# A change to a kernel

A Trainium2 kernel in raw Bass. Each change is traced through the code before it is run; then its result is given, and at the end why.

## The kernel

This version passes the check below. Parts that the changes do not touch are left out, as marked.

~~~python
from contextlib import ExitStack
import numpy as np
import concourse.bass as bass
from concourse import mybir
F32 = mybir.dt.float32
BF16 = mybir.dt.bfloat16
I32 = mybir.dt.int32
ALU = mybir.AluOpType
ACT = mybir.ActivationFunctionType
X = mybir.AxisListType.X
NB, T, C = 32, 112, 256
NH, DH = 16, 16
WINDOW = 128
assert T <= WINDOW
GB = 4
NG = NB // GB
# ... lines 17 to 20 left out
NE, NGRP, INTER, AINTER = 32, 16, 512, 128
HID = 128
NST = 6
TOKENS = NB * T
CAP = int(1.25 * TOKENS / NE)
HC = CAP // 2
ROW = C + NE
FIND = 8
FINDS = -(-CAP // FIND)
PAD = FIND * FINDS
HALF = PAD // 2
# ... lines 32 to 37 stand in the diff
WHOLE = "counts of up to 896 are whole in 16 bits"
WARM = 12
IDLE = {7: 24, 12: 7, 14: 2}
ABOVE = float(2 << DBITS)
KE = INTER // 128
KD = KE + 1
WE_COLS = 2 * 2 * INTER + KE * C
WA_COLS = 2 * 2 * AINTER + C
SCALE = 0.05
# ... lines 47 to 53 stand in the diff
TAB_FIRST = TAB["parity"].stop
def table():
    t = np.zeros((128, TAB_COLS), np.float32)
    t[:, TAB["ident"]] = np.eye(128)
    half = DH // 2
    freq = (1.0 / 10000.0 ** (np.arange(half, dtype=np.float32) / half)).astype(np.float32)
    ang = np.arange(T, dtype=np.float32)[None, :] * freq[:, None]
    row = np.arange(128)
    t[:, TAB["cos"]] = np.cos(ang)[row % half]
    t[:, TAB["sin"]] = np.sin(ang)[row % half] * np.where(row % DH < half, -1.0, 1.0)[:, None]
    q = np.arange(T)
    t[:T, TAB["causal"]] = np.where(q[None, :] > q[:, None], -1e30, 0.0)
# ... lines 66 to 74 stand in the diff
STEPS_OF = [4 ** (ROUNDS - 1 - r) for r in range(ROUNDS)]
BOUND_COLS = (CANDS + 1) * ROUNDS + CANDS + 1
SRT_COLS = BOUND_COLS + 4 * ROUNDS
def search_table():
    t = np.zeros((128, SRT_COLS), np.float32)
# ... lines 80 to 85 stand in the diff
        eng.wait_ge(sem, value)
class Plain:
    def __init__(self, sem):
        self.sem = sem
    def __call__(self, eng):
        eng.sem_inc(self.sem, 1)
class Chain:
    def __init__(self, eng, sem):
        self.eng, self.sem, self.base, self.n = eng, sem, 0, 0
    def __call__(self, ins, then=None):
# ... lines 96 to 98 left out
        if then:
            then(self.eng)
# ... lines 101 to 103 left out
    def leave(self, trips):
        assert self.n == self.per_trip, (self.sem, self.n, self.per_trip)
        self.base, self.n = self.outer + trips * self.per_trip, 0
FRONT = [(0, "K", 0), (2, "K", 1), (3, "V", 0), (4, "X", 0), (5, "X", 1), (6, "Q", 0), (8, "Q", 1), (11, "V", 1)]
FRONT_FIRST = [(0, "K", 0), (2, "K", 1), (4, "X", 0), (5, "X", 1), (6, "Q", 0), (7, "Q", 1), (9, "V", 0), (10, "V", 1)]
ROTATE_FIRST = (1, 4, 7, 8)
WARM_FIRST = {("K", 1): 12, ("X", 1): 1}
# ... lines 111 to 122 left out
XF_STATS = {10: ("mean", "min"), 12: ("max", "zeros")}
SIZES = 9
LOGITS = {1: (0, 1), 3: (2, 3), 7: (4, 5), 20: (6,)}
EARLY_ROWS = (slice(0, 16), slice(16, 24), slice(24, 28))
# ... lines 127 to 133 left out
def at_step(s, lag, front, own, prev):
    found = []
# ... lines 136 to 161 left out
def program(nc, d, ctx):
    def sb(name, shape, dt=F32):
        return ctx.enter_context(nc.sbuf_tensor(name, shape, dt))
    def sem(name):
        return ctx.enter_context(nc.semaphore(name))
    tab = sb("tab", [128, TAB_COLS])
# ... lines 168 to 173 left out
    spare = sb("spare", [128, 2])
    r2t = sb("r2t", [HID, NE])
    slot_row = sb("slot_row", [HC, 2, NE], I32)
    pairs = [ctx.enter_context(nc.psum_tensor(f"pair{i}", [128, 2, 512], F32)) for i in range(2)]
    banks = [pairs[i // 2][:, i % 2, :] for i in range(4)]
# ... lines 179 to 182 left out
    def take(parts, shape, dt=F32):
        n = int(np.prod(shape))
        words = n if dt in (F32, I32) else (n + 1) // 2
        a = arena[:, used[0]:used[0] + words]
        used[0] += words
        assert used[0] <= ARENA, used[0]
        a = a if dt == F32 else a.bitcast(dt)
        names = "abcd"[:len(shape)]
        if len(shape) > 1:
            a = a.rearrange(f"p ({' '.join(names)}) -> p {' '.join(names)}", **dict(zip(names, shape)))
        return a[0:parts]
    wq, wk, wv = (take(128, [2, C]) for _ in range(3))
    ctxt = [take(128, [2, NT]) for _ in range(2)]
# ... lines 196 to 198 left out
    proj = [take(128, [NT]) for _ in range(2)]
    prot = [take(128, [NT]) for _ in range(2)]
    assert NG % 2 == 0
# ... lines 202 to 213 left out
    mv1, mv2, mv3 = (take(T, [GB, 2]) for _ in range(3))
    rs1, rs2, tmp4 = (take(T, [GB]) for _ in range(3))
    bns = take(T, [GB, 6])
    kz = [take(128, [2, 2, T]) for _ in range(2)]
    vx = [take(T, [GB * NH // 2, 4, DH]) for _ in range(2)]
    nmx = [take(T, [2, HU]) for _ in range(2)]
    pr = [take(T, [HU, T]) for _ in range(2)]
    prt = [take(T, [HU, T]) for _ in range(4)]
    den = [take(T, [NH]) for _ in range(2)]
    rden, rdenx = take(T, [NH]), take(T, [C])
    rdent, attt = take(128, [2, T]), take(128, [2, T])
    x1 = [take(T, [GB, C]) for _ in range(2)]
# ... lines 226 to 233 left out
    prb, w0, w1 = (take(T, [NB, NE]) for _ in range(3))
    top8, key8 = (take(T, [NB, 8]) for _ in range(2))
    sc = take(T, [CHB, NCH, NE])
    sc_flat = sc.rearrange("p j c e -> p (j c e)")
    col = [take(T, [NB]) for _ in range(4)]
    assert used[0] <= free_early
    se = take(128, [CHB * T])
    F16 = mybir.dt.float16
    digit_bits = [take(128, [CHB * T], I32) for _ in range(DIGITS)]
    digit = [take(128, [CHB * T], F16) for _ in range(DIGITS)]
    live = [digit[0]] + [take(128, [CHB * T], F16) for _ in range(DIGITS - 1)]
    over = take(128, [CHB * T], F16)
    junk = [take(128, [CHB * T], F16) for _ in range(CANDS)]
    srt = take(128, [SRT_COLS])
    reached, scalar_cand = take(128, [CANDS + 1]), take(128, [2])
# ... lines 249 to 264 stand in the diff
    xet = [take(128, [2, CAP]) for _ in range(2)]
    th = [take(128, [CAP]) for _ in range(2)]
    gs = [take(128, [CAP]) for _ in range(2)]
    hh = [take(128, [KD, CAP]) for _ in range(2)]
    yt = [take(128, [2, CAP]) for _ in range(2)]
    yr = [take(HC, [2, C]) for _ in range(2)]
    fill = hpre[0:HC, 0:2 * ROW].rearrange("p (s c) -> p s c", s=2)
    zero = hpre[0:HC, 0:2 * C].rearrange("p (s c) -> p s c", s=2)
# ... lines 273 to 294 left out
    o_rows = d["out"][0:TOKENS, :].rearrange("(n p) c -> p n c", p=T)
    t_rows = d["rows"][0:TOKENS, :].rearrange("(n p) c -> p n c", p=T)
# ... lines 297 to 324 left out
    def keep_warm(times, weights, data, bank=BS[0]):
        for _ in range(times):
# ... lines 327 to 333 left out
    def load_expert(e, j):
        for i in range(PIECES):
            cols = slice(i * PIECE, (i + 1) * PIECE)
# ... lines 337 to 342 left out
        load_expert(2 * p + 1, 2 * slot + 1)
    s_lg, s_sub, s_e = sem("logits_ready"), sem("logits_shifted"), sem("exp_of_logits")
    s_dig, s_scr, s_set = sem("digits_in"), sem("scores_by_token"), sem("scores_turned")
# ... lines 346 to 351 stand in the diff
    EARLY = (NG - 1) * GB
    assert EARLY_ROWS[-1].stop == EARLY
    LATE = slice(EARLY, NB)
    def bound_at(r):
        at = r * (CANDS + 1) + CANDS
        return srt[:, at:at + 1]
    def ahead(r, first, n):
        at = BOUND_COLS + 4 * r + first
        return srt[:, at:at + n]
    def routing_scalar(act):
        def shifted_exp(rows, count):
            act.wait_ge(s_sub, count)
            nc.scalar.activation(w0[:, rows, :], w0[:, rows, :], ACT.Exp).then_inc(s_e, 1)
        attention_done(act)
        shifted_exp(LATE, len(EARLY_ROWS) + 1)
        for h in range(2):
            act.wait_ge(s_set, h + 1)
            nc.scalar.copy(se[:, h * GB * T:(h + 1) * GB * T], banks[2 + h][:, 0:GB * T]).then_inc(s_kept, 1)
        for k in range(DIGITS):
            for r in range(ROUNDS):
                act.wait_ge(s_cand, (ROUNDS + 1) * k + r + 1)
                signal(act, nc.scalar.activation(scalar_cand, ahead(r, 0, 2),
                                                 ACT.Identity, bias=bound_at(r)), s_sc, ROUNDS * k + r + 1)
                with nc.allow_low_precision(reason=WHOLE):
# ... lines 376 to 381 stand in the diff
            at = start + (b - rows.start) * NE
            last = nc.tensor.matmul(banks[bank][0:T, at:at + NE], hpre[:, b * T:(b + 1) * T], r2t[:],
                                    start=True, stop=True)
        last.then_inc(s_lg, 1)
    def routing_tensor(pe):
        attention_done(pe)
        logits(pe, LATE, BS[0])
        for j in range(CHB):
# ... lines 390 to 392 left out
                                       sc_flat[:, j * 128:(j + 1) * 128], ident[0:T, 0:T])
            if j % GB == GB - 1:
                last.then_inc(s_set, 1)
# ... lines 396 to 416 stand in the diff
        n = rows.stop - rows.start
        dve.wait_ge(s_lg, count)
        lg = banks[bank][0:T, start:start + n * NE].rearrange("p (b e) -> p b e", e=NE)
        link(nc.vector.tensor_reduce(col[0][:, rows], lg, X, ALU.max))
        link(nc.vector.tensor_tensor(w0[:, rows, :], lg, over_e(col[0][:, rows]), ALU.subtract))
        dve.sem_inc(s_sub, 1)
    def choose(dve, link, rows, part, count):
        n = rows.stop - rows.start
        c = [a[:, rows] for a in col]
        p, u, v = (a[:, rows, :] for a in (prb, w0, w1))
        second = lambda a: over_e(a[:, rows, 1])
        if part == 0:
            dve.wait_ge(s_e, count)
            link(nc.vector.tensor_reduce(c[1], u, X, ALU.add))
            link(nc.vector.reciprocal(c[2], c[1]))
        elif part == 1:
            link(nc.vector.tensor_tensor(p, u, over_e(c[2]), ALU.mult))
        elif part in (2, 6):
            values, out = (prb, top8) if part == 2 else (w0, key8)
            for b in range(rows.start, rows.stop):
                last = nc.vector.max(out[:, b, :], values[:, b, :])
            link(last)
        elif part == 3:
            link(nc.vector.tensor_tensor(v, p, second(top8), ALU.subtract))
        elif part == 4:
            link(nc.vector.scalar_tensor_tensor(u, v, 0.0, over_b(tab[0:T, TAB["rev"]], n), ALU.is_ge, ALU.mult))
        elif part == 5:
            link(nc.vector.scalar_tensor_tensor(u, v, 0.0, u, ALU.is_gt, ALU.add))
        elif part == 7:
            link(nc.vector.tensor_tensor(v, u, second(key8), ALU.is_ge))
        elif part == 8:
            for b in range(rows.start, rows.stop, min(n, CHB)):
                at = slice(b, b + min(n, CHB))
                first = b % CHB
                last = nc.vector.tensor_tensor(sc[:, first:first + min(n, CHB), b // CHB, :], prb[:, at, :], w1[:, at, :],
                                               ALU.mult)
            link(last)
    def token_weights(link, part):
        if part == 0:
            link(nc.vector.tensor_tensor(col[0], top8[:, :, 0], top8[:, :, 1], ALU.add))
        elif part == 1:
            link(nc.vector.reciprocal(col[3], col[0]))
        elif part == 2:
            link(nc.vector.tensor_scalar(col[3], col[3], gates[0:T, 2:3], None, ALU.mult))
        else:
            chunk = part - 3
            at = slice(chunk * CHB, (chunk + 1) * CHB)
# ... lines 464 to 475 stand in the diff
            choose(dve, link, LATE, part, len(EARLY_ROWS) + 1)
        dve.sem_inc(s_scr, 1)
        def take_digit(k, h):
            half_of = slice(h * GB * T, (h + 1) * GB * T)
            shift = DBITS * (DIGITS - 1 - k)
            link(nc.vector.tensor_scalar(digit_bits[k][:, half_of], se.bitcast(I32)[:, half_of], shift, (1 << DBITS) - 1,
                                         ALU.logical_shift_right, ALU.bitwise_and))
        def to_float(k, h):
            half_of = slice(h * GB * T, (h + 1) * GB * T)
            link(nc.vector.tensor_scalar(digit[k][:, half_of], digit_bits[k][:, half_of], 1.0, None, ALU.add))
        def beside(n):
            if n < 4 * (DIGITS - 1):
# ... lines 488 to 492 left out
            else:
                token_weights(link, n - 4 * (DIGITS - 1))
# ... lines 495 to 499 left out
        for k in range(DIGITS):
            if k:
                top = found[:, k - 1:k]
# ... lines 503 to 508 stand in the diff
                for j, n in ((0, CHB * T), (1, KEPT)):
                    with nc.allow_low_precision(reason=WHOLE):
                        last = nc.vector.scalar_tensor_tensor(junk[j][:, 0:n], live[k][:, 0:n],
                                                              bound_at(r),
                                                              ahead(r, 2 + j, 1).to_broadcast([128, n]), ALU.add, ALU.is_ge,
                                                              accum_out=cnt[:, j:j + 1])
                last.then_inc(s_cnt, 1)
                beside(ROUNDS * k + r)
                dve.wait_ge(s_tot, ROUNDS * k + r + 1)
                signal(dve, nc.vector.scalar_tensor_tensor(reached, banks[4][:, 0:CANDS + 1], 0.0,
                                                           srt[:, r * (CANDS + 1):(r + 1) * (CANDS + 1)],
# ... lines 520 to 570 stand in the diff
    s_gs = sem("gated")
    LAST = NE - 4
    def experts_sync(sp):
        with nc.sync.Fori(0, NE // 4 - 1) as i:
# ... lines 575 to 579 left out
    def experts_pool(pool):
# ... lines 581 to 583 left out
        def fetch(e, h):
            nc.gpsimd.indirect_dma_start(xr[e % 4][:, h, :], None, d["rows"], bass.IndirectOffsetOnAxis(
                ap=slot_row[:, h, e:e + 1], axis=0)).then_inc(s_xr[e % 4], 16)
        def add(e):
# ... lines 588 to 591 left out
            for h in range(2):
                if e == NE - 1 and h == 1:
                    pool.wait_ge(s_yr, NE + 1)
                nc.gpsimd.indirect_dma_start(d["out"], bass.IndirectOffsetOnAxis(
                    ap=slot_row[:, h, e:e + 1], axis=0), yr[e % 2][:, h, :], None,
                    compute_op=ALU.add).then_inc(s_added, 16)
        for h in range(2):
            pool.wait_ge(s_slot, h + 1)
            for e in range(4):
# ... lines 601 to 606 stand in the diff
        pool.wait_ge(s_added, 32 * NE)
    def experts_scalar(act):
        def rows_turned(e, j):
            act.wait_ge(s_xrt, e + 1)
            nc.scalar.copy(xet[j % 2].rearrange("p c t -> p (c t)"), banks[4][:, 0:2 * CAP]).then_inc(s_xet, 1)
        def expert(e, j, last):
            for k in range(KD):
                n, m = KD * e + k, KD * j + k
                act.wait_ge(s_up, n + 1)
                wait(act, s_gs, n - 1)
                nc.scalar.activation(th[m % 2], banks[m % 4][:, 0:CAP], ACT.Tanh, scale=0.5).then_inc(s_th, 1)
            if not last:
# ... lines 619 to 626 stand in the diff
        with nc.scalar.Fori(1, NE // 4 - 1) as i:
            for j in range(4):
                expert(4 * i + j, j, False)
        for j in range(4):
            expert(NE - 4 + j, j, j == 3)
    def experts_vector(dve, link):
        def turned(e, j, halves=False):
            dve.wait_ge(s_yw, e + 1)
            wait(dve, s_added, 32 * (e - 1))
            for h in range(2):
                last = nc.vector.tensor_scalar(yr[j % 2][:, h, :], banks[7][0:HC, h * C:(h + 1) * C],
# ... lines 638 to 644 stand in the diff
                n, m = KD * e + k, KD * j + k
                dve.wait_ge(s_th, n + 1)
                signal(dve, nc.vector.scalar_tensor_tensor(gs[m % 2], th[m % 2], 1.0, banks[m % 4][:, 0:CAP],
                                                           ALU.add, ALU.mult), s_gs, n + 1)
                if k == 0:
                    wait(dve, s_yt, e - 1)
                if k < KE:
                    nc.vector.tensor_tensor(hh[j % 2][:, k, :], gs[m % 2], banks[m % 4][:, CAP:2 * CAP],
                                            ALU.mult).then_inc(s_hh, 1)
                else:
# ... lines 655 to 663 stand in the diff
    def experts_tensor(pe):
        def turn_rows(e, j, loads):
            pe.wait_ge(s_xr[j], 32 * loads)
            wait(pe, s_xet, e)
            for c in range(2):
                for h in range(2):
                    last = nc.tensor.transpose(banks[4][:, c * CAP + h * HC:c * CAP + (h + 1) * HC],
                                               xr[j][:, h, c * 128:(c + 1) * 128], ident[0:HC, 0:HC])
            last.then_inc(s_xrt, 1)
        def up(e, j, k):
            n, m = KD * e + k, KD * j + k
            wait(pe, s_hh, n - 3)
            w, width, at = (we[j // 2][j % 2], INTER, k * 128) if k < KE else (wa[j // 2], AINTER, 0)
            for part in range(2):
                for c in range(2):
                    col0 = c * 2 * width + part * width + at
                    last = nc.tensor.matmul(banks[m % 4][:, part * CAP:(part + 1) * CAP], w[:, col0:col0 + 128],
                                            xet[j % 2][:, c, :], start=(c == 0), stop=(c == 1))
            last.then_inc(s_up, 1)
        def down(e, j, k):
            pe.wait_ge(s_hh, KD * e + k + 1)
            if k == 0:
# ... lines 686 to 698 stand in the diff
                                               yt[j % 2][:, o, h * HC:(h + 1) * HC], ident)
            last.then_inc(s_yw, 1)
        def four(i, loads, first, last_four):
            for j in range(4):
                e = 4 * i + j
                pe.wait_ge(w_sem[j], 16 * PIECES * loads)
                if j % 2 == 0:
                    pe.wait_ge(a_sem[j // 2], 16 * loads)
                pe.wait_ge(s_xet, e + 1)
                for k in range(KD):
                    up(e, j, k)
                    if k == 0 and not (first and j == 0):
                        turn_back(e - 1, (j - 1) % 4)
                    if k >= 2:
                        down(e, j, k - 2)
                if j < 3:
                    turn_rows(e + 1, j + 1, loads)
                elif not last_four:
                    turn_rows(e + 1, 0, loads + 1)
                down(e, j, KD - 2)
# ... lines 719 to 727 stand in the diff
    @block.sync
    def _(sp):
        nc.sync.dma_start(ctxt[0], d["ctx"][0]).then_inc(s_ctx[0], 16)
        nc.sync.dma_start(xin, x_rows[:, 0:GB, :]).then_inc(s_xin, 16)
# ... lines 732 to 734 left out
        def fill_slots():
            sp.wait_ge(s_filled, 1)
            nc.sync.dma_start(d["rows"][TOKENS:TOKENS + CAP, :].rearrange("(s p) c -> p s c", p=HC),
                              fill).then_inc(s_fo, 16)
            nc.sync.dma_start(d["out"][TOKENS:TOKENS + CAP, :].rearrange("(s p) c -> p s c", p=HC),
                              zero).then_inc(s_fo, 16)
        def group(g, par, front, own, prev, _=1):
# ... lines 742 to 760 left out
                wait(sp, s_ln2a, g)
                plain(sp)
                nc.sync.dma_start(t_rows[:, bass.ds(GB * (g - 1), GB), 0:C], xf).then_inc(s_xfc, 16)
        sp.sem_inc(s_xfc, 1)
# ... lines 765 to 770 stand in the diff
        experts_sync(sp)
    @block.gpsimd
    def _(pool):
        link = Chain(pool, s_pool)
        nc.gpsimd.memset(hpre[0:HC, 0:2 * ROW], 0.0).then_inc(s_filled, 1)
        nc.gpsimd.memset(half_pow[:, 0:4], -0.5)
        link(nc.gpsimd.memset(half_pow[:, 4:8], 0.5))
        def ln1_rstd(n):
            wait(pool, s_mv1, n + 1)
            plain(pool)
            link(nc.gpsimd.tensor_scalar(tmp4, mv1[:, :, 1], 1e-5, None, ALU.add))
            signal(pool, nc.gpsimd.tensor_tensor(rs1, tmp4, half_pow[:, 0:4], ALU.pow), s_rs1, n + 1)
        def add_bias(n, par):
# ... lines 784 to 787 left out
            for b in range(GB):
                last = nc.gpsimd.tensor_tensor(x1[par][:, b, :], xin[:, b, :], gbo, ALU.add)
            signal(pool, last, s_xb, n + 1)
        def rope(n, par, z):
            wait(pool, s_rot, 4 * n + z + 1)
            link(nc.gpsimd.tensor_tensor(prot[z % 2].rearrange("p (b t) -> p b t", b=GB),
                                         prot[z % 2].rearrange("p (b t) -> p b t", b=GB),
                                         tab[:, TAB["sin"]].unsqueeze(1).to_broadcast([128, GB, T]), ALU.mult))
# ... lines 796 to 801 left out
            signal(pool, nc.gpsimd.tensor_tensor(dst, pcos[z % 2], prot[z % 2], ALU.add), s_rope, 4 * n + z + 1)
        def spread(n, par, b):
# ... lines 804 to 806 left out
            signal(pool, nc.gpsimd.tensor_tensor(
                kz[b % 2], kt[par][:, :, b * T:(b + 1) * T].unsqueeze(2).to_broadcast([128, 2, 2, T]),
                tab[:, TAB["parity"]].unsqueeze(1).unsqueeze(3).to_broadcast([128, 2, 2, T]),
                ALU.mult), s_kz, GB * n + b + 1)
        def ln2_rstd(r):
            wait(pool, s_ln2, r + 1)
            plain(pool)
            link(nc.gpsimd.tensor_scalar(tmp4, mv2[:, :, 1], 1e-5, None, ALU.add))
            signal(pool, nc.gpsimd.tensor_tensor(rs2, tmp4, half_pow[:, 0:4], ALU.pow), s_rs2, r + 1)
        def router_stats(r):
            wait(pool, s_mean, r + 1)
            plain(pool)
            link(nc.gpsimd.tensor_scalar(tmp4, mv3[:, :, 1], float(C) / (C - 1), None, ALU.mult))
            link(nc.gpsimd.tensor_tensor(st[:, :, 1], tmp4, half_pow[:, 4:8], ALU.pow))
            link(nc.gpsimd.tensor_tensor(tmp4, mv3[:, :, 0], mv3[:, :, 0], ALU.mult))
            link(nc.gpsimd.tensor_tensor(tmp4, tmp4, mv3[:, :, 1], ALU.add), plain)
            link(nc.gpsimd.tensor_scalar(tmp4, tmp4, float(C), None, ALU.mult))
            signal(pool, nc.gpsimd.tensor_tensor(st[:, :, 4], tmp4, half_pow[:, 4:8], ALU.pow), s_st, r + 1)
        def group(g, par, front, own, prev, _=1):
# ... lines 826 to 854 left out
    def _(act):
# ... lines 856 to 858 left out
        nc.scalar.dma_start(tab[:, 0:TAB_FIRST], d["table"][:, 0:TAB_FIRST]).then_inc(s_tab, 16)
        nc.scalar.dma_start(gbo, d["bo"].partition_broadcast(T)).then_inc(s_bo, 16)
        nc.scalar.dma_start(bvb, d["bv"].partition_broadcast(T)).then_inc(s_const, 16)
        nc.scalar.dma_start(tab[:, TAB_FIRST:], d["table"][:, TAB_FIRST:]).then_inc(s_const, 16)
# ... lines 863 to 865 left out
        def item(q, par, kind, what, j, n, first, tail):
# ... lines 867 to 870 left out
            if what == "X":
# ... lines 872 to 876 left out
                act.sem_inc(s_mf[kind], 1)
            elif what in "KQ":
# ... lines 879 to 883 left out
                act.sem_inc(s_mf[kind], 1)
            elif what == "T":
# ... lines 886 to 888 left out
                act.sem_inc(s_mf[kind], 1)
            elif what == "S":
                nc.scalar.activation(stt, src[0:NST, 0:NT], ACT.Copy,
                                     scale=tab[0:NST, TAB["share"]]).then_inc(s_xft, 1)
                act.wait_ge(s_xft, 3 * q + 3)
                act.sem_inc(s_mf[kind], 1)
# ... lines 895 to 907 left out
        def group(g, par, front, own, prev, _=1):
            for s in range(STEPS):
# ... lines 910 to 916 left out
                if own:
# ... lines 918 to 922 left out
                    for j in range(HU):
                        h = head_of(k, j)
                        last = nc.scalar.activation(pr[s % 2][:, j, :], banks[BS[s % 4]][0:T, j * T:(j + 1) * T],
                                                    ACT.Exp, bias=nmx[s // 2 % 2][:, s % 2, j:j + 1],
                                                    accum_out=den[b % 2][:, h:h + 1])
# ... lines 928 to 945 left out
                if not front and step in RAISED:
                    h = RAISED.index(step)
                    act.wait_ge(s_sub, h + 1)
                    rows = EARLY_ROWS[h]
                    nc.scalar.activation(w0[:, rows, :], w0[:, rows, :], ACT.Exp).then_inc(s_e, 1)
# ... lines 951 to 956 left out
    def _(dve):
        link = Chain(dve, s_dve)
# ... lines 959 to 961 left out
        def ln1_stats(n):
# ... lines 963 to 970 left out
            dve.sem_inc(s_mv1, 1)
# ... lines 972 to 978 left out
        def rotate(n, z):
# ... lines 980 to 984 left out
            nc.vector.tensor_tensor(pcos[z % 2].rearrange("p (b t) -> p b t", b=GB),
                                    proj[z % 2].rearrange("p (b t) -> p b t", b=GB),
                                    tab[:, TAB["cos"]].unsqueeze(1).to_broadcast([128, GB, T]),
                                    ALU.mult).then_inc(s_rot, 1)
        def rotate_all(z):
# ... lines 990 to 996 left out
            dve.sem_inc(s_rot, 1)
            link(nc.vector.tensor_tensor(by_batch(prot[z % 2]), by_batch(prot[z % 2]), each("sin"), ALU.mult))
            nc.vector.tensor_tensor(qt[0][:, z - 2, :], pcos[z % 2], prot[z % 2], ALU.add).then_inc(s_rope, 1)
        def values(q, par, j, kind, n, bank):
# ... lines 1001 to 1009 left out
            dve.sem_inc(s_mf[kind], 1)
        def residual(q, par, b, kind, n):
# ... lines 1012 to 1016 left out
            dve.sem_inc(s_mf[kind], 1)
        def residual_stats(q, par, b):
# ... lines 1019 to 1025 left out
            if b == GB - 1:
                link(nc.vector.bn_stats(bns[:, b, :], x1[par][:, b, :]), plain)
                link(nc.vector.bn_aggr(mv2[:, b, :], bns[:, b, :]))
                dve.sem_inc(s_ln2, 1)
# ... lines 1030 to 1036 left out
        def xf_stats(r, part):
            if part == "mean":
# ... lines 1039 to 1044 left out
                dve.sem_inc(s_mean, 1)
# ... lines 1046 to 1048 left out
            elif part == "max":
                link(nc.vector.tensor_reduce(st[:, :, 3], xf, X, ALU.max))
                dve.sem_inc(s_mv3, 1)
            else:
                wait(dve, s_size, r + 1)
                for b in range(GB):
                    last = nc.vector.tensor_scalar(size[:, b, :], size[:, b, :], 1e-6, None, ALU.is_lt, ALU.add,
                                                   accum_out=st[:, b, 5:6])
                last.then_inc(s_zc, 1)
        def group(g, par, front, own, prev, _=1):
            for s in range(STEPS):
# ... lines 1060 to 1063 left out
                for back, u in unit_at(s, ATT, own, prev):
                    if u % NU == 0:
                        wait(dve, s_rdent, GB * (g - back) + u // NU + 1)
                        wait(dve, s_pv, GU // 2 * (g - back) + (u + NU) // 2)
                        nc.vector.tensor_tensor(attt.rearrange("p c t -> p (c t)"), banks[BO][:, 0:2 * T],
                                                rdent.rearrange("p c t -> p (c t)"), ALU.mult).then_inc(s_att, 1)
                if own and s % 2 == 0:
                    wait(dve, s_s, GU * g + s + 2)
                    nc.vector.tensor_reduce(nmx[s // 2 % 2], pairs[s // 2 % 2][0:T, :, 0:HU * T].rearrange(
                        "p u (h k) -> p u h k", h=HU), X, ALU.max, negate=True).then_inc(s_mx, 1)
# ... lines 1074 to 1111 left out
                if not front and step in SHIFTED:
                    h = SHIFTED.index(step)
                    rows = EARLY_ROWS[h]
                    shift_logits(dve, link, rows, BM[0], rows.stop // GB, rows.start // GB % GB * GB * NE)
                if not front:
                    for h, part in CHOOSE.get(step, ()):
                        choose(dve, link, EARLY_ROWS[h], part, h + 1)
                    if not own and s == STEPS - 1:
                        dve.sem_inc(s_scr, 1)
        dve.wait_ge(s_gate, 1)
        nc.vector.tensor_scalar(gates[:, 2:3], gates[:, 1:2], 0.5, None, ALU.mult).then_inc(s_setup, 1)
        dve.wait_ge(s_bqk, 16)
        nc.vector.tensor_scalar(bqk[:, 2:4], bqk[:, 2:4], DH ** -0.5, None, ALU.mult).then_inc(s_gate, 1)
        ln1_stats(0)
        dve.wait_ge(s_tab, 16)
        nc.vector.tensor_copy(identb, tab[0:T, TAB["ident"]][:, 0:T]).then_inc(s_setup, 1)
        nc.vector.tensor_copy(causalb, tab[0:T, TAB["causal"]]).then_inc(s_setup, 1)
        dve.wait_ge(s_bo, 16)
        nc.vector.tensor_scalar(gbo, gbo, gates[0:T, 0:1], None, ALU.mult).then_inc(s_gate, 1)
# ... lines 1131 to 1134 left out
    def _(pe):
# ... lines 1136 to 1138 left out
        def item(q, par, loads, kind, what, j, n, first, tail, between):
            out = banks[BM[n % 3 if first else kind]]
            wait(pe, s_mf[kind], n - 2 if first else FIRST[kind] + len(KINDS[kind]) * q + n)
            if what in "XT":
                rows = xn if what == "X" else xf
# ... lines 1144 to 1187 left out
        def scores(g, par, s):
# ... lines 1189 to 1197 left out
            for t in range(2):
                for i in range(2):
                    rows = slice(32 * (k + i), 32 * (k + i) + 32)
# ... lines 1201 to 1211 left out
        def weigh(q, par, u):
# ... lines 1213 to 1219 left out
            for j in range(HU):
                for i in range(2):
                    h = head_of(k + i, j)
                    rows = slice(32 * (k + i), 32 * (k + i) + 32)
# ... lines 1224 to 1234 left out
        def sums(g, own, prev, s):
# ... lines 1236 to 1246 left out
        def group(g, par, front, own, prev, loads=1):
            for s in range(STEPS):
                if own and s % 2 == 0:
                    scores(g, par, s)
# ... lines 1251 to 1255 left out
                for kind, back, what, j, n in at_step(s, 0, front, own, prev):
                    if front and not own and j == 0 and what in "XQV":
                        if what == "X":
                            pe.wait_ge(s_tab, 16)
                        elif what == "Q":
# ... lines 1261 to 1264 left out
                    item(g - back, (par + back) % 2, loads, kind, what, j, n, front and not own, not front and not own,
                         lambda: sums(g, own, prev, s))
# ... lines 1267 to 1271 left out
                if s != HIDDEN or not prev:
                    sums(g, own, prev, s)
# ... lines 1274 to 1286 left out
        pe.sem_inc(s_mf[2], FIRST[2])
        groups(nc.tensor.Fori, group)
        routing_tensor(pe)
        experts_tensor(pe)
def kernel(**inputs):
    import concourse.bacc as bacc
    from concourse.bass_utils import run_bass_kernel_spmd
    a = {n: np.asarray(v) for n, v in inputs.items()}
    halves = lambda w: np.ascontiguousarray(w.T.reshape(2, 128, -1).transpose(1, 0, 2))
    up = a["L0_ffn_w_up"].transpose(0, 2, 1).reshape(NE, 2, 128, 2 * INTER).transpose(0, 2, 1, 3).reshape(NE, 128, -1)
    down = a["L0_ffn_w_down"].transpose(0, 2, 1).reshape(NE, KE, 128, C).transpose(0, 2, 1, 3).reshape(NE, 128, -1)
    aup = a["L0_ffn_a_up"].transpose(0, 2, 1).reshape(NGRP, 2, 128, 2 * AINTER).transpose(0, 2, 1, 3)
    adown = a["L0_ffn_a_down"].transpose(0, 2, 1)
    r1 = a["L0_ffn_r1_w"]
    ctx_t = a["ctx_1024"][:, :T].transpose(2, 0, 1).reshape(2, 128, NG, NT).transpose(2, 1, 0, 3)
    arrays = {
# ... lines 1303 to 1309 stand in the diff
        "bv": a["L0_xattn_bv"], "bo": a["L0_xattn_bo"],
        "gates": np.concatenate([a["g_xattn"], a["g_ffn"]]),
        "r1t": halves(r1[:, :C]), "r1s": r1[:, C:].T, "r1b": a["L0_ffn_r1_b"].reshape(HID, 1),
        "r2t": a["L0_ffn_r2_w"].T,
        "w_experts": np.concatenate([up, down], axis=2),
        "w_adapters": np.concatenate([aup.reshape(NGRP, 128, -1), adown], axis=2),
    }
    arrays = {f"{n}_in": np.ascontiguousarray(v) for n, v in arrays.items()}
# ... lines 1318 to 1320 left out
    d["out"] = nc.dram_tensor("rows_out", (TOKENS + CAP, C), F32, kind="ExternalOutput").ap()
    d["rows"] = nc.dram_tensor("rows", (TOKENS + CAP, ROW), F32).ap()
    build(nc, d)
    r = run_bass_kernel_spmd(nc, [arrays], core_ids=[0])
    return r.results[0]["rows_out"][:TOKENS].reshape(NB, T, C)
~~~

## The check

Each version is built for the chip and then run in the instruction-level simulator with its race detector on. The run must end, and the outputs must be finite and agree with the reference within bounds. A version can fail by a data race, a semaphore race, a deadlock, NaN or inf, wrong values, a read of memory that it has not written, or a refusal by the build. The simulator fills memory that was never written with NaN and refuses most reads of bytes that still belong to an earlier tile. The race detector takes semaphore waits and drains, with what follows from them, as order. Queue order serves between TensorE's matmuls and transposes, except in the row-tile case below; on another engine it does not order a compute instruction's write after an earlier compute instruction's read, whatever the distance. It also counts as data races, when nothing orders them, two engines on one PSUM bank and 32-partition quadrant, reads included; two matmuls from different row tiles of one tiling mode into one bank and quadrant; and two Pool instructions in which different Q7 cores both read or both write the same 16 partitions, the cores being counted from each operand's start partition. A wait on an engine's compute instruction covers its earlier compute instructions. Most reads of SBUF or PSUM bytes last written under another tensor's name are refused, padding included.

## Change 1, to the kernel above

~~~diff
--- before.py
+++ after.py
@@ -32,6 +32,15 @@
 WAKE = 6
 assert HALF % FIND == 0 and HC <= HALF
 NCH, CHB = 4, NB // 4
+GE = 16
+LAST_ROUNDS = (11, 12)
+LISTS = NE // GE
+LCH = 128 // GE
+LB = NB // LCH
+LT = LB * T
+BESIDE = (1, 2, 3)
+LISTED = 8
+assert FINDS < len(BESIDE) * LISTED and LISTS == 2 and LISTED % 4 == 0
 DIGITS, DBITS, ROUNDS, CANDS = 3, 10, 5, 3
 TAKEN = 320
 KEPT = CHB * T - TAKEN
@@ -47,7 +56,7 @@
 TAB = {}
 _at = 0
 for _name, _n in (("ident", 128), ("cos", T), ("sin", T), ("causal", T), ("parity", 2),
-                  ("rev", NE), ("chunk", 128), ("before", 128), ("seek", PAD), ("first", 1), ("spare", 2), ("share", 1)):
+                  ("rev", NE), ("chunk", 128), ("seek", PAD), ("spare", 2), ("share", 1)):
     TAB[_name] = slice(_at, _at + _n)
     _at += _n
 TAB_COLS = _at
@@ -66,9 +75,7 @@
     t[:, TAB["rev"]] = 1 - np.arange(NE) / NE
     t[:, TAB["parity"]] = (row[:, None] // DH) % 2 == np.arange(2)[None, :]
     t[:, TAB["chunk"]] = (row[:, None] % NE) == (row[None, :] % NE)
-    t[:, TAB["before"]] = t[:, TAB["chunk"]] * (row[:, None] < row[None, :])
     t[:, TAB["seek"]] = 1 + np.arange(PAD)
-    t[:, TAB["first"]] = ((row // NE) * CHB * T - TOKENS)[:, None]
     t[:, TAB["share"]] = np.where(row == NST - 1, 1.0 / C, 1.0)[:, None]
     t[:, TAB["spare"]] = TOKENS + row[:, None] + HC * np.arange(2)[None, :]
     return t
@@ -80,6 +87,27 @@
     for r, step in enumerate(STEPS_OF):
         t[:, r * (CANDS + 1):r * (CANDS + 1) + CANDS] = -step
         t[:, BOUND_COLS + 4 * r:BOUND_COLS + 4 * r + 4] = [0.5 - 3 * step, 0.5 - 2 * step, step - 0.5, 2 * step - 0.5]
+    return t
+LAY = {"chunk": slice(0, 128), "before": slice(128, 256), "spread": slice(256, 256 + 128 * LISTS)}
+LAY["first"] = slice(LAY["spread"].stop, LAY["spread"].stop + 1)
+LAY_COLS = LAY["first"].stop
+def lists_table():
+    t = np.zeros((128, LAY_COLS), np.float32)
+    row = np.arange(128)
+    chunk = row // GE
+    t[:, LAY["chunk"]] = (row[:, None] % GE) == (row[None, :] % GE)
+    t[:, LAY["before"]] = t[:, LAY["chunk"]] * (chunk[:, None] < chunk[None, :])
+    for g in range(LISTS):
+        t[:, LAY["spread"]][:, g * 128:(g + 1) * 128] = row[:, None] == g * GE + row[None, :] % GE
+    t[:, LAY["first"]] = (chunk * LT - TOKENS)[:, None]
+    return t
+def regroup_table():
+    t = np.zeros((128, LISTS, 2, 128), np.float16)
+    row = np.arange(128)
+    for g in range(LISTS):
+        for h in range(2):
+            chunk, expert = row // GE, g * GE + row % GE
+            t[:, g, h] = (row[:, None] == chunk // 2 * NE + expert) & (chunk % 2 == h)
     return t
 def wait(eng, sem, value):
     if not (isinstance(value, int) and value <= 0):
@@ -249,16 +277,18 @@
     needed = take(128, [CANDS + 1], F16)
     cnt = take(128, [4], F16)
     same, half = take(128, [128], F16), take(128, [128], F16)
-    found, found_i = take(128, [DIGITS]), take(128, [DIGITS], I32)
-    vb = take(128, [1])
-    thd, thr = take(NE, [NE]), take(T, [NE])
-    gt, eq, pg, pe_ = (take(128, [CHB * T], BF16) for _ in range(4))
-    vbq = take(128, [2])
-    counts, bases = take(128, [3]), take(128, [2])
-    place = take(128, [CHB * T + PAD], BF16)
-    at = take(128, [PAD], I32).bitcast(mybir.dt.uint32)
+    found = take(128, [DIGITS])
+    lay = take(128, [LAY_COLS])
+    regroup = take(128, [LISTS, 2, 128], F16)
+    bound, low = take(128, [2]), take(128, [1])
+    bound_of = take(128, [LISTS, 2])
+    kept = take(128, [LT], F16)
+    gt, eq, pg, pe_ = (take(128, [LT], BF16) for _ in range(4))
+    counts, bases = take(128, [LISTS, 3]), take(128, [LISTS, 2])
+    place = [take(128, [LT + PAD], BF16) for _ in range(LISTS)]
+    at = [take(128, [PAD], I32).bitcast(mybir.dt.uint32) for _ in range(LISTS)]
     shift = take(128, [PAD])
-    row_id = take(128, [PAD])
+    row_id = [take(128, [PAD]) for _ in range(LISTS)]
     ones = take(128, [T])
     used[0] = 0
     xr = [take(HC, [2, ROW]) for _ in range(4)]
@@ -346,6 +376,9 @@
     s_cnt, s_tot = sem("chunk_counts"), sem("totals")
     s_counted, s_base, s_placed, s_found = sem("chosen_counted"), sem("bases"), sem("row_ids"), sem("rows_found")
     s_slot, s_wake = sem("slot_rows"), sem("search_nearly_done")
+    s_lay, s_live, s_regrouped, s_bound, s_spread = (sem(n) for n in (
+        "lists_tables_in", "last_digits_ready", "digits_regrouped", "bounds_found", "bounds_spread"))
+    s_second, s_based = sem("second_scores_kept"), sem("second_bases_kept")
     s_kept = sem("turned_kept")
     s_cand, s_sc = sem("bounds"), sem("scalar_candidates")
     s_wts, s_wout = sem("weights_of_tokens"), sem("weights_of_tokens_out")
@@ -376,6 +409,8 @@
                     nc.scalar.activation(junk[2], live[k], ACT.Sign, bias=scalar_cand[:, 0:1], accum_out=cnt[:, 2:3])
                     nc.scalar.activation(over[:, KEPT:], live[k][:, KEPT:], ACT.Sign, bias=scalar_cand[:, 1:2],
                                          accum_out=cnt[:, 3:4]).then_inc(s_cnt, 1)
+        act.wait_ge(s_regrouped, 2)
+        nc.scalar.copy(kept, banks[7][:, 0:LT]).then_inc(s_second, 1)
     def logits(pe, rows, bank, start=0):
         for b in range(rows.start, rows.stop):
             pe.wait_ge(s_mf[2], FIRST[2] + len(ROUTE) * (b // GB + 1))
@@ -396,21 +431,35 @@
         pe.wait_ge(s_cand, 1)
         for r in range(DIGITS * ROUNDS):
             nc.tensor.matmul(banks[4][:, 0:CANDS + 1], same, needed, start=True, stop=False)
+            if r in LAST_ROUNDS:
+                g = LAST_ROUNDS.index(r)
+                pe.wait_ge(s_lay, 16 * 2)
+                pe.wait_ge(s_live, 1)
+                for h in range(2):
+                    last = nc.tensor.matmul(banks[6 + g][:, 0:LT], regroup[:, g, h, :],
+                                            live[DIGITS - 1][:, h * LT:(h + 1) * LT], start=(h == 0), stop=(h == 1))
+                last.then_inc(s_regrouped, 1)
             pe.wait_ge(s_cnt, 2 * r + 2)
             nc.tensor.matmul(banks[4][:, 0:CANDS], same, cnt[:, 0:CANDS], start=False, stop=False)
             nc.tensor.matmul(banks[4][:, 1:2], half, cnt[:, 3:4], start=False, stop=True).then_inc(s_tot, 1)
             pe.wait_ge(s_cand, r // ROUNDS * (ROUNDS + 1) + r % ROUNDS + 2)
-        pe.wait_ge(s_counted, 1)
-        nc.tensor.matmul(banks[5][:, 0:2], tab[:, TAB["before"]], counts[:, 1:3], start=True, stop=False)
-        nc.tensor.matmul(banks[5][:, 0:2], tab[:, TAB["chunk"]], counts[:, 0:2], start=False,
-                         stop=True).then_inc(s_base, 1)
+        pe.wait_ge(s_bound, 1)
+        for g in range(LISTS):
+            last = nc.tensor.matmul(banks[5][:, 2 * g:2 * g + 2], lay[:, LAY["spread"]][:, g * 128:(g + 1) * 128], bound,
+                                    start=True, stop=True)
+        last.then_inc(s_spread, 1)
+        list_bases(pe, 0, banks[5][:, 16:18])
         for h in range(2):
             if h == 1:
                 pe.wait_ge(s_wake, 1)
                 keep_warm(4, ident[0:T, 0:T], tab[0:T, 0:NT])
             pe.wait_ge(s_found, h + 1)
-            nc.tensor.matmul(banks[5 + h][0:HC, 0:NE], row_id[:, h * HC:(h + 1) * HC],
-                             tab[:, TAB["chunk"]][:, 0:NE], start=True, stop=True).then_inc(s_placed, 1)
+            nc.tensor.matmul(banks[5 + h][0:HC, 0:GE], row_id[0][:, h * HC:(h + 1) * HC],
+                             lay[:, LAY["chunk"]][:, 0:GE], start=True, stop=True).then_inc(s_placed, 1)
+    def list_bases(pe, g, out):
+        pe.wait_ge(s_counted, g + 1)
+        nc.tensor.matmul(out, lay[:, LAY["before"]], counts[:, g, 1:3], start=True, stop=False)
+        nc.tensor.matmul(out, lay[:, LAY["chunk"]], counts[:, g, 0:2], start=False, stop=True).then_inc(s_base, 1)
     over_b = lambda a, n: a.unsqueeze(1).to_broadcast([T, n, NE])
     over_e = lambda a: a.unsqueeze(2).to_broadcast([T, a.shape[1], NE])
     def shift_logits(dve, link, rows, bank, count, start=0):
@@ -464,12 +513,13 @@
             nc.vector.tensor_tensor(wts[:, at, :], sc[:, :, chunk, :], over_e(col[3][:, at]), ALU.mult).then_inc(s_wts, 1)
     def routing_vector(dve, link):
         attention_done(dve)
-        nc.vector.memset(counts[:, 0:1], 0.0)
+        nc.vector.memset(counts[:, :, 0], 0.0)
         for j, n in enumerate((CAP, CAP - NCH * TAKEN // 2, 2 * CAP - TOKENS, -1)):
             nc.vector.memset(needed[:, j:j + 1], -n / NCH)
         nc.vector.tensor_copy(same, tab[:, TAB["chunk"]])
         nc.vector.tensor_scalar(half, tab[:, TAB["chunk"]], 0.5, None, ALU.mult)
-        nc.vector.tensor_copy(place[:, CHB * T:], tab[:, TAB["seek"]])
+        for g in range(LISTS):
+            nc.vector.tensor_copy(place[g][:, LT:], tab[:, TAB["seek"]])
         link(nc.vector.tensor_scalar(shift, tab[:, TAB["seek"]], -1.0, None, ALU.add))
         shift_logits(dve, link, LATE, BS[0], NG)
         for part in range(PARTS):
@@ -503,6 +553,8 @@
                 nc.vector.tensor_scalar(over, live[k - 1], top, ABOVE, ALU.is_gt, ALU.mult)
                 link(nc.vector.scalar_tensor_tensor(live[k], live[k - 1], top, digit[k], ALU.is_equal, ALU.mult))
                 link(nc.vector.tensor_tensor(live[k], live[k], over, ALU.add))
+                if k == DIGITS - 1:
+                    dve.sem_inc(s_live, 1)
             link(nc.vector.memset(bound_at(0), -1.0))
             dve.sem_inc(s_cand, 1)
             for r in range(ROUNDS):
@@ -520,51 +572,55 @@
                                                            ALU.is_ge, ALU.mult, accum_out=bound_at(r + 1)),
                        s_cand, (ROUNDS + 1) * k + r + 2)
             link(nc.vector.tensor_scalar(found[:, k:k + 1], bound_at(ROUNDS), -1.0, None, ALU.mult))
-        link(nc.vector.tensor_scalar(found_i, found, -1.0, None, ALU.add))
-        for k in range(DIGITS - 1):
-            last = nc.vector.tensor_scalar(found_i[:, k:k + 1], found_i[:, k:k + 1], DBITS * (DIGITS - 1 - k), None,
-                                           ALU.logical_shift_left)
-        link(last)
-        link(nc.vector.tensor_tensor(vb.bitcast(I32), found_i[:, 0:1], found_i[:, 1:2], ALU.bitwise_or))
-        link(nc.vector.tensor_tensor(vb.bitcast(I32), vb.bitcast(I32), found_i[:, 2:3], ALU.bitwise_or))
-        link(nc.vector.tensor_scalar(vbq[:, 0:1], vb, 0.0, None, ALU.is_le))
-        link(nc.vector.scalar_tensor_tensor(vbq[:, 1:2], vbq[:, 0:1], -1.0, vb, ALU.mult, ALU.add))
-        nc.vector.tensor_scalar(gt, se, vb, None, ALU.is_gt, ALU.add, accum_out=counts[:, 1:2])
-        link(nc.vector.tensor_scalar(eq, se, vbq[:, 1:2], None, ALU.is_equal, ALU.add, accum_out=counts[:, 2:3]))
-        dve.sem_inc(s_counted, 1)
-        dve.wait_ge(s_base, 1)
-        link(nc.vector.tensor_copy(bases, banks[5][:, 0:2]))
-        nc.vector.tensor_tensor_scan(pg, gt, gt, bases[:, 0:1], ALU.add, ALU.max)
-        link(nc.vector.tensor_tensor_scan(pe_, eq, eq, bases[:, 1:2], ALU.add, ALU.max))
-        nc.vector.tensor_tensor(pg, pg, gt, ALU.mult)
-        link(nc.vector.tensor_tensor(pe_, pe_, eq, ALU.mult))
-        link(nc.vector.tensor_tensor(place[:, 0:CHB * T], pg, pe_, ALU.add))
-        def rows_at(h):
-            some = slice(h * HALF, (h + 1) * HALF)
-            link(nc.vector.scalar_tensor_tensor(row_id[:, some], at[:, some], tab[:, TAB["first"]], shift[:, some], ALU.add,
-                                                ALU.subtract))
-            link(nc.vector.scalar_tensor_tensor(row_id[:, some], at[:, some], float(CHB * T), row_id[:, some], ALU.is_lt,
-                                                ALU.mult))
-            dve.sem_inc(s_found, 1)
-        def slots(h):
-            dve.wait_ge(s_placed, h + 1)
-            nc.vector.tensor_scalar(slot_row[:, h, :], banks[5 + h][0:HC, 0:NE], tab[0:HC, TAB["spare"]][:, h:h + 1], None,
-                                    ALU.add).then_inc(s_slot, 1)
+        link(nc.vector.tensor_reduce(low, found, X, ALU.add))
+        link(nc.vector.tensor_scalar(low, low, DIGITS + 0.5, 2 * ABOVE, ALU.is_lt, ALU.mult))
+        nc.vector.tensor_copy(bound[:, 0:1], found[:, DIGITS - 1:DIGITS])
+        link(nc.vector.tensor_tensor(bound[:, 1:2], found[:, DIGITS - 1:DIGITS], low, ALU.add))
+        dve.sem_inc(s_bound, 1)
+        dve.wait_ge(s_regrouped, 2)
+        dve.wait_ge(s_spread, 1)
+        link(nc.vector.tensor_copy(bound_of.rearrange("p g k -> p (g k)"), banks[5][:, 0:2 * LISTS]))
+        list_ranks(dve, link, 0, banks[6][:, 0:LT], banks[5][:, 16:18])
         for i in range(FINDS):
-            some = slice(i * FIND, (i + 1) * FIND)
-            end = CHB * T + (i + 1) * FIND
-            last = nc.vector.max_index(at[:, some], place[:, end - FIND:end], place[:, 0:end])
+            last = find(0, i)
             if (i + 1) * FIND == HALF:
                 link(last)
-                rows_at(0)
+                list_rows(dve, link, 0, slice(0, HALF))
             elif (i + 1) * FIND == HALF + 2 * FIND:
-                slots(0)
+                list_slots(dve, 0, 0, banks[5][0:HC, 0:GE]).then_inc(s_slot, 1)
             elif i == FINDS - 1 - WAKE:
                 link(last)
                 dve.sem_inc(s_wake, 1)
         link(last)
-        rows_at(1)
-        slots(1)
+        list_rows(dve, link, 0, slice(HALF, PAD))
+        list_slots(dve, 0, 1, banks[6][0:HC, 0:GE]).then_inc(s_slot, 1)
+        dve.wait_ge(s_second, 1)
+        list_ranks(dve, link, 1, kept, banks[7][:, 0:2], s_based)
+    def list_ranks(dve, link, g, scores, sums, then=None):
+        nc.vector.tensor_scalar(gt, scores, bound_of[:, g, 0:1], None, ALU.is_gt, ALU.add, accum_out=counts[:, g, 1:2])
+        link(nc.vector.tensor_scalar(eq, scores, bound_of[:, g, 1:2], None, ALU.is_equal, ALU.add, accum_out=counts[:, g, 2:3]))
+        dve.sem_inc(s_counted, 1)
+        dve.wait_ge(s_base, g + 1)
+        link(nc.vector.tensor_copy(bases[:, g, :], sums))
+        if then:
+            dve.sem_inc(then, 1)
+        nc.vector.tensor_tensor_scan(pg, gt, gt, bases[:, g, 0:1], ALU.add, ALU.max)
+        link(nc.vector.tensor_tensor_scan(pe_, eq, eq, bases[:, g, 1:2], ALU.add, ALU.max))
+        nc.vector.tensor_tensor(pg, pg, gt, ALU.mult)
+        link(nc.vector.tensor_tensor(pe_, pe_, eq, ALU.mult))
+        link(nc.vector.tensor_tensor(place[g][:, 0:LT], pg, pe_, ALU.add))
+    def find(g, i):
+        end = LT + (i + 1) * FIND
+        return nc.vector.max_index(at[g][:, i * FIND:(i + 1) * FIND], place[g][:, end - FIND:end], place[g][:, 0:end])
+    def list_rows(dve, link, g, some):
+        row = row_id[g][:, some]
+        link(nc.vector.scalar_tensor_tensor(row, at[g][:, some], lay[:, LAY["first"]], shift[:, some], ALU.add, ALU.subtract))
+        link(nc.vector.scalar_tensor_tensor(row, at[g][:, some], float(LT), row, ALU.is_lt, ALU.mult))
+        dve.sem_inc(s_found, 1)
+    def list_slots(dve, g, h, rows):
+        dve.wait_ge(s_placed, h + 1 if g == 0 else 4)
+        return nc.vector.tensor_scalar(slot_row[:, h, g * GE:(g + 1) * GE], rows, tab[0:HC, TAB["spare"]][:, h:h + 1], None,
+                                       ALU.add)
     s_xet, s_xrt, s_up, s_th, s_hh, s_yt, s_yts, s_yw, s_yr = (sem(n) for n in (
         "xet_ready", "rows_turned", "up_done", "tanh_ready", "hidden_ready", "down_done", "yt_ready",
         "y_turned", "y_ready"))
@@ -601,6 +657,8 @@
                 fetch(e, h)
         for e in range(NE):
             add(e)
+            if e + 4 == GE:
+                pool.wait_ge(s_slot, 3)
             if e + 4 < NE:
                 fetch(e + 4, 0)
                 fetch(e + 4, 1)
@@ -619,8 +677,7 @@
                 rows_turned(e + 1, (j + 1) % 4)
             act.wait_ge(s_yt, e + 1)
             wait(act, s_yw, e - 1)
-            nc.scalar.copy(yt[j % 2][:, 0, :], banks[5][:, 0:CAP])
-            nc.scalar.copy(yt[j % 2][:, 1, :], banks[6][:, 0:CAP]).then_inc(s_yts, 1)
+            nc.scalar.copy(yt[j % 2].rearrange("p o t -> p (o t)"), banks[5][:, 0:2 * CAP]).then_inc(s_yts, 1)
         rows_turned(0, 0)
         for j in range(4):
             expert(j, j, False)
@@ -638,7 +695,7 @@
                                                xr[j][:, h, bass.ds(C + e, 1)], None, ALU.mult)
                 if halves or h == 1:
                     last.then_inc(s_yr, 1)
-        def expert(e, j, first):
+        def expert(e, j, first, listing=False):
             for k in range(KD):
                 if k == 1 and not first:
                     turned(e - 1, (j - 1) % 4)
@@ -655,9 +712,19 @@
                     nc.vector.scalar_tensor_tensor(hh[j % 2][:, k, :], gs[m % 2], SCALE,
                                                    banks[m % 4][:, CAP:2 * CAP], ALU.mult,
                                                    ALU.mult).then_inc(s_hh, 1)
-        for j in range(4):
-            expert(j, j, j == 0)
-        with nc.vector.Fori(1, NE // 4) as i:
+                if listing and k in BESIDE:
+                    i = len(BESIDE) * e + BESIDE.index(k)
+                    if i < FINDS - 1:
+                        find(1, i)
+                    elif i == FINDS - 1:
+                        link(find(1, i))
+                    elif i == FINDS:
+                        list_rows(dve, link, 1, slice(0, PAD))
+        for e in range(LISTED):
+            expert(e, e % 4, e == 0, True)
+        list_slots(dve, 1, 0, banks[6][0:HC, 0:GE])
+        list_slots(dve, 1, 1, banks[6][0:HC, GE:2 * GE]).then_inc(s_slot, 1)
+        with nc.vector.Fori(LISTED // 4, NE // 4) as i:
             for j in range(4):
                 expert(4 * i + j, j, False)
         turned(NE - 1, 3, True)
@@ -686,13 +753,15 @@
                 wait(pe, s_yts, e)
             w, col0 = (we[j // 2][j % 2], 4 * INTER + k * C) if k < KE else (wa[j // 2], 4 * AINTER)
             for o in range(2):
-                last = nc.tensor.matmul(banks[5 + o][:, 0:CAP], w[:, col0 + o * 128:col0 + (o + 1) * 128],
-                                        hh[j % 2][:, k, :], start=(k == 0), stop=(k == KD - 1))
+                last = nc.tensor.matmul(banks[5][:, o * CAP:(o + 1) * CAP], w[:, col0 + o * 128:col0 + (o + 1) * 128],
+                                        hh[j % 2][:, k, :], start=(k == 0 and o == 0), stop=(k == KD - 1 and o == 1))
             if k == KD - 1:
                 last.then_inc(s_yt, 1)
         def turn_back(e, j):
             pe.wait_ge(s_yts, e + 1)
             wait(pe, s_yr, e)
+            if isinstance(e, int) and e == 0:
+                pe.wait_ge(s_based, 1)
             for h in range(2):
                 for o in range(2):
                     last = nc.tensor.transpose(banks[7][0:HC, h * C + o * 128:h * C + (o + 1) * 128],
@@ -719,9 +788,16 @@
                 down(e, j, KD - 1)
         pe.wait_ge(s_slot, 2)
         keep_warm(3, ident[0:T, 0:T], tab[0:T, 0:NT])
+        pe.wait_ge(s_second, 1)
+        list_bases(pe, 1, banks[7][:, 0:2])
         turn_rows(0, 0, 1)
-        four(0, 1, True, False)
-        with nc.tensor.Fori(1, NE // 4 - 1) as i:
+        for i in range(LISTED // 4):
+            four(i, i + 1, i == 0, False)
+        pe.wait_ge(s_found, 3)
+        for h in range(2):
+            nc.tensor.matmul(banks[6][0:HC, h * GE:(h + 1) * GE], row_id[1][:, h * HC:(h + 1) * HC],
+                             lay[:, LAY["chunk"]][:, 0:GE], start=True, stop=True).then_inc(s_placed, 1)
+        with nc.tensor.Fori(LISTED // 4, NE // 4 - 1) as i:
             four(i, i + 1, False, False)
         four(NE // 4 - 1, NE // 4, False, True)
         turn_back(NE - 1, 3)
@@ -765,6 +841,8 @@
         groups(nc.sync.Fori, group)
         attention_done(sp)
         nc.sync.dma_start(srt, d["search"]).then_inc(s_dig, 16)
+        nc.sync.dma_start(lay, d["lists"]).then_inc(s_lay, 16)
+        nc.sync.dma_start(regroup, d["regroup"]).then_inc(s_lay, 16)
         load_pair(1, 1)
         sp.wait_ge(s_wts, NCH)
         nc.sync.dma_start(t_rows[:, :, C:C + NE], wts[:]).then_inc(s_wout, 16)
@@ -1303,7 +1381,7 @@
         "x": a["x"].reshape(TOKENS, C),
         "ctx": ctx_t,
         "table": table(),
-        "search": search_table(),
+        "search": search_table(), "lists": lists_table(), "regroup": regroup_table(),
         "wq": halves(a["L0_xattn_Wq"]), "wk": halves(a["L0_xattn_Wk"]),
         "wv": halves(a["L0_xattn_Wv"]), "wo": halves(a["L0_xattn_Wo"]),
         "bqk": np.concatenate([a["L0_xattn_bk"].reshape(2, 128), a["L0_xattn_bq"].reshape(2, 128)]).T,
~~~

### Trace

**1. Hunks in order.**
- Constants: GE=16, LISTS=2, LCH=8, LB=4, LT=448, LAST_ROUNDS, BESIDE, LISTED=8.
- `TAB` loses `before` and `first`. New tables are `lists_table` (`LAY`, 513 columns) and `regroup_table` (fp16).
- Arena: `found_i`, `vb`, `thd`, `thr`, `vbq` go. `lay`, `regroup`, `bound`, `low`, `bound_of`, `kept` come. `place`, `at`, `row_id` are doubled.
- Seven new semaphores.
- ACT copies bank 7 to `kept`.
- PE: regroup matmuls to banks 6 and 7; spread and bases in bank 5; slot sums with 16 columns.
- DVE: bounds as digits; `list_ranks`, `find`, `list_rows`, `list_slots`.
- Pool waits `s_slot` 3 before `fetch(16)`.
- `down` puts both halves in bank 5, and ACT copies them at once.
- DVE experts 0 to 7 are unrolled with finds beside them. PE unrolls two `four` calls. `turn_back(0)` waits `s_based`.
- SP loads `lay` and `regroup`; `arrays` gains two entries.

**2. Constants.** CAP=140, HC=70, FINDS=18, PAD=144, HALF=72. The assert `FINDS < 24` holds, and LISTED % 4 is 0. One bank holds 512 fp32, so 448 columns fit.

**3. Space.** The replaced block took 3+1+32+32+1792+2+3+2+520+144+144+144+112 = 2931 words after `found`. The new one takes 513+256+2+1+4+224+896+6+4+592+288+144+288+112 = 3330. Arena growth is 399 words, and `tab` shrinks by 129. ARENA and the first offset are left out, so no total can be formed.

**4. Does the second list survive the expert buffers, which restart at `used[0] = 0`?** The printed expert tiles take 2304+560+280+280+1400+560+1024 = 6408 words. `prb` to `col` take 4736 at least, then `se` 896, `digit_bits` 2688, `digit` 1344, the other `live` 896, `over` 448 and `junk` 1344. `lay` therefore starts past word 12352, and `kept`, `place[1]`, `at[1]`, `row_id[1]` are later still. They lie above the expert tiles. Where `we` and `wa` lie is left out.

**5. Regroup mapping.** A source row is chunk4*32+expert, with columns for eight batches. `regroup[:, g, h, :]` has a one where the row equals `chunk // 2 * NE + expert` and `chunk % 2 == h`. Output partition 37 of g=1 has chunk 2 and expert 21. It takes row 53 with h=0, which is tokens 896 to 1343, and `first` there is 2*448-3584. That agrees. The outputs whose h does not match add zero, so each output gets one value.

**6. Are the values exact?** `live[2]` is 0, 1 to 1024, or 2048; fp16 holds all of them, and `kept` too. Every column of `live[2]` is written by the linked operations before `dve.sem_inc(s_live, 1)`. PE waits for that and for `s_lay` 32, the sum of both DMAs, so a partial completion cannot pass. The Trainium skill's DMA page says only the full count means the data landed; two transfers at 16 each give 32 only when both are full.

**7. Threshold meaning.** `gt` is live > found[2]: tokens above in a higher digit carry 2048, and those below carry 0. `eq` is live == found[2], so all three digits match. With a zero threshold every found is 1, the sum 3 < 3.5 gives `low` = 4096, and the equality bound is 4097, which no value meets. The old `vbq` excluded the same case. The smallest nonzero threshold gives sum 4, so it is not excluded.

**8. Spread.** `spread[k, m]` is k == g*16 + m%16, a row of chunk 0. `same` makes `found` equal in all four chunks, so one row is enough. `bound` is written over all 128 partitions before `s_bound`, so the zero weights meet finite data. The second `start=True` in bank 5 clears bits, not data; per the skill's PSUM page the finished columns 0:2 stay.

**9. Loop semaphores.** At r=9 PE waits `s_cand` 12, at r=10 it waits 14. DVE raises `s_live` before 13. At r=11 PE can pass without needing anything that waits on it. `s_regrouped` becomes 1 at r=11 and 2 at r=12; DVE and ACT wait 2. Bank 4's open group is in another bank, so the regroup `start` does not touch its bits. Older readers of banks 6 and 7 precede many `s_cnt` increments that PE has waited for.

**10. Bases.** Column 0 is before*gt + chunk*0. Column 1 is before*eq + chunk*gt. These are the intended rank offsets, and `counts[:, :, 0]` is zeroed. In bank 5 the DVE read of 0:4 is linked before `s_counted` 1, which PE awaits before writing 16:18. DVE reads 16:18 after `s_base` 1.

**11. Finds.** `place[g]` is 448 ranks then seeks 1 to 144. For i=17 `end` is 592, the last column. A missing rank finds its own position at 448 or later, and `is_lt` LT zeroes the row. Chosen ranks are at most 140, exact in bf16. The 16-column sum over `chunk` plus `spare` gives a token or TOKENS+slot. `gt`, `eq`, `pg`, `pe_` are reused for g=1 after the linked write of `place[0]` and later links, so write after read is ordered.

**12. Bank 7.** ACT reads it for `kept` and raises `s_second`. PE waits for `s_second` 1 and, in `list_bases`, `s_counted` 2, then writes columns 0:2. DVE waits `s_base` 2, copies, links and raises `s_based`. Can `turn_back(0)` overtake the copy? It is called in expert 1 with an integer e, so `pe.wait_ge(s_based, 1)` stands. DVE's own path needs only `s_second` and `s_base`, so no cycle forms.

**13. Down in bank 5.** k=0, o=0 has `start=True` and clears the bank's bits on all quadrants. k=0, o=1 overwrites clear bits. From k=1 both add. A start on o=1 would have dropped the bits of o=0, but the flag is `k == 0 and o == 0`. The last matmul alone raises `s_yt`. ACT copies 280 columns into a contiguous `yt`. `wait(pe, s_yts, e)` protects the next expert's first write. DVE's bank 5 slot read precedes `s_slot` 2.

**14. Listing beside experts.** i = 3e + index. Expert 0 does 0,1,2; expert 3 does 9,10,11; expert 5 does 15,16 and the linked 17. Expert 6 at k=1 has i=18 and calls `list_rows`, so `s_found` is 3. `list_ranks` linked `place[1]` first. `lay` is ordered for DVE through PE's `s_regrouped`.

**15. Could the late list deadlock?** PE finishes four(0) and four(1), the latter turning rows of expert 8 from `fetch(8)`, which follows `add(4)`. It then waits `s_found` 3, already due in expert 6. It raises `s_placed` to 3 and 4, and DVE waits 4 after expert 7. Pool needs `s_slot` 3 only after `add(12)`. Bank 6 is no longer written by `down`, and its old reader is before `s_slot` 2. The unmarked first slot write is covered by the second's increment. No cycle closes.

**16. Trip indices.** DVE covers 0 to 7, then Fori(2, 8): 8 to 31. PE does fours 0, 1, 2 to 6, and 7. Five stages times four experts is 20, a multiple of 4, so `e % 4` keeps the bank phase. The added links stand outside the Fori body.

**17. Inputs.** `lists` is fp32 and `regroup` fp16, matching their tiles. The lines that give DRAM tensors their dtype are left out. If they forced fp32, the sync DMA would cast, which the skill's DMA page ties to GpSimd. That stays open and no printed line shows it.

**18. Weighing.** No printed access fails. The riskiest new access is PE's write of bank 7 in `turn_back(0)` against DVE's read of the second bases, closed by `pe.wait_ge(s_based, 1)`. Residual doubts are the hidden dtype line and arena size. The forecast is a pass.

Verdict before the run: it passes the check (chance of passing: 77 in 100).

### Result

The version passed the check.

## Why change 1 passed

A near version failed with a data race:

~~~text
PsumBankConflict: PSUM bank conflict (core 0): DVE READ(bank6) and the earlier PE WRITE(bank6) both use PSUM bank 6, partitions 0-31, and nothing orders them: the earlier instruction is PE instruction #2316 and engine DVE is only synchronized with PE instructions through #2315.
Prior Instruction I-6867 :  PE Matmult out=[dt.float32@bank6_set+16:[[512, 70], [1, 16]]] in=[dt.float32@arena_set+12537:[[25440, 128], [1, 16]], dt.float32@arena_set+15681:[[25440, 128], [1, 70]]] start_tensor_calc=True stop_tensor_calc=True tile_size=(128, 128) tile_position=(0, 0)  update:S[row_ids]++1
[cut]
~~~

From that version to this one:

~~~diff
--- before.py
+++ after.py
@@ -619,5 +619,5 @@
         dve.sem_inc(s_found, 1)
     def list_slots(dve, g, h, rows):
-        dve.wait_ge(s_placed, 2 * g + h + 1)
+        dve.wait_ge(s_placed, h + 1 if g == 0 else 4)
         return nc.vector.tensor_scalar(slot_row[:, h, g * GE:(g + 1) * GE], rows, tab[0:HC, TAB["spare"]][:, h:h + 1], None,
                                        ALU.add)
~~~

The easiest place to break is bank 6. After the second `four`, PE writes two sums there: columns 0:16, then 16:32. Each adds one to `s_placed`, taking it to 3 and then 4. DVE reads `banks[6][0:HC, 0:GE]` first, so it depends only on the first sum's data, yet the second matmul writes the same bank and quadrants.

`dve.wait_ge(s_placed, h + 1 if g == 0 else 4)` makes both reads of list 1 wait for both matmuls. List 0 can wait 1 and then 2, because its two results lie in banks 5 and 6.

The near version had `2 * g + h + 1`, which gives 3 for g=1, h=0. Its message names exactly this. The Matmult writes 16 columns at `bank6_set+16` and updates `row_ids`, the name of `s_placed`. It is PE instruction #2316, while DVE is ordered only through #2315. The columns are disjoint, but the checker's stated rule and the Trainium skill's PSUM page both count bank and 32-partition quadrant, not address. The value 4 removes the overlap.

For another reuse of a bank by two engines, in bank 7, `pe.wait_ge(s_based, 1)` keeps `turn_back(0)` behind the copy of the second bases.

On a chip. No chip run of this version is shown, and a pass in the simulator leaves that open.

The trace in hindsight. The forecast was right. Step 15 comes nearest to the deciding line: "DVE waits 4 after expert 7". It used that value only to rule out a deadlock and never asked what a wait of 3 would allow in bank 6. Step 18 ranked bank 7 as the riskiest access; that check is sound, but the near version's fault was in bank 6. Steps 3 and 17 left the arena total and the DRAM dtypes open, and the pass settles both for the check. Step 4 left the place of `we` and `wa` open, and step 9's remark on older readers of banks 6 and 7 leaned on unprinted lines; the pass shows no conflict there in the simulator.

To carry over. When several matmuls put separate column ranges into one PSUM bank and each raises the semaphore, check that the first read by another engine waits for the last of those matmuls in its quadrants that does not itself wait for that read, not just for the one that made its data.
